# Whole GNN layer as a hand-synchronised five-engine kernel: layer norm, hi/lo float32r feature matmuls, masked attention aggregation over eight row groups, gated epilogue

A Trainium2 kernel in raw Bass, reviewed for correctness before it was run.

## The reference

~~~python
import numpy as np
import jax
import jax.numpy as jnp
def _softmax(x, axis=-1):
    return jax.nn.softmax(x, axis=axis)
def _gelu(x):
    return jax.nn.gelu(x, approximate=True)
def _silu(x):
    return jax.nn.silu(x)
def _sigmoid(x):
    return jax.nn.sigmoid(x)
def _layernorm(x, axis=-1, eps=1e-05):
    m = jnp.mean(x, axis=axis, keepdims=True)
    v = jnp.var(x, axis=axis, keepdims=True)
    return (x - m) / jnp.sqrt(v + eps)
def _scatter_add(tgt, idx, src, axis=0):
    return tgt.at[idx].add(src)
def _segment_sum(src, seg, n):
    return jax.ops.segment_sum(src, seg, n)
kernel_name = 'mk_adj_preln_d1_adj_r2_63244f'
def setup_inputs(seed: int=0):
    np.random.seed(seed)
    _w = jnp.asarray
    def _rec_inputs():
        import jax
        import jax.numpy as jnp
        _gk = jax.random.key(seed)
        x = -0.0005963 + 1.001 * jax.random.normal(jax.random.fold_in(_gk, 1), (4096, 256), jnp.float32)
        _w = (1.0 + jnp.arange(4096, dtype=jnp.float32)) ** (-0.5)
        _w = _w / _w.mean()
        _pij = jnp.clip(0.00195312 * _w[:, None] * _w[None, :], 0.0, 1.0)
        _a = jax.random.uniform(jax.random.fold_in(_gk, 2), (4096, 4096)) < _pij
        _af = _a.astype(jnp.float32)
        adj = _af
        return (x, adj)
    x, adj = _rec_inputs()
    def _L0_gnn_setup():
        import jax, jax.numpy as jnp
        import numpy as np
        N = 3072
        D_IN = 256
        D_OUT = 256
        DENSITY = 0.005
        key = jax.random.key(seed)
        ks = jax.random.split(key, 12)
        x = jax.random.normal(ks[0], (N, D_IN), dtype=jnp.float32)
        adj_a = (jax.random.uniform(ks[1], (N, N)) < DENSITY).astype(jnp.float32)
        adj_b = (jax.random.uniform(ks[2], (N, N)) < DENSITY).astype(jnp.float32)
        W_sa = jax.random.normal(ks[3], (D_IN, D_OUT), dtype=jnp.float32) * (1.414 / np.sqrt(D_IN + D_OUT))
        a_sa = jax.random.normal(ks[4], (1, 2 * D_OUT), dtype=jnp.float32) * (1.414 / np.sqrt(1 + 2 * D_OUT))
        stdv = 1.0 / np.sqrt(D_OUT)
        W_gcnb = jax.random.uniform(ks[5], (D_IN, D_OUT), minval=-stdv, maxval=stdv, dtype=jnp.float32)
        b_gcnb = jax.random.uniform(ks[6], (D_OUT,), minval=-stdv, maxval=stdv, dtype=jnp.float32)
        s = 1.0 / np.sqrt(2 * D_IN)
        Wa = jax.random.uniform(ks[7], (1, 2 * D_IN), minval=-s, maxval=s, dtype=jnp.float32)
        ba = jax.random.uniform(ks[8], (1,), minval=-s, maxval=s, dtype=jnp.float32)
        Wb = jax.random.uniform(ks[9], (1, 2 * D_IN), minval=-s, maxval=s, dtype=jnp.float32)
        bb = jax.random.uniform(ks[10], (1,), minval=-s, maxval=s, dtype=jnp.float32)
        return {'x': x, 'adj_a': adj_a, 'adj_b': adj_b, 'W_sa': W_sa, 'a_sa': a_sa, 'W_gcnb': W_gcnb, 'b_gcnb': b_gcnb, 'Wa': Wa, 'ba': ba, 'Wb': Wb, 'bb': bb}
    _L0_gnn_all = _L0_gnn_setup()
    _L0_gnn_in = {k: v for k, v in _L0_gnn_all.items() if k in ('W_sa', 'a_sa', 'W_gcnb', 'b_gcnb', 'Wa', 'ba', 'Wb', 'bb')}
    del _L0_gnn_all
    return {'x': x, 'adj': adj, 'L0_gnn_W_sa': _L0_gnn_in['W_sa'], 'L0_gnn_a_sa': _L0_gnn_in['a_sa'], 'L0_gnn_W_gcnb': _L0_gnn_in['W_gcnb'], 'L0_gnn_b_gcnb': _L0_gnn_in['b_gcnb'], 'L0_gnn_Wa': _L0_gnn_in['Wa'], 'L0_gnn_ba': _L0_gnn_in['ba'], 'L0_gnn_Wb': _L0_gnn_in['Wb'], 'L0_gnn_bb': _L0_gnn_in['bb']}
def reference(x, adj, L0_gnn_W_sa, L0_gnn_a_sa, L0_gnn_W_gcnb, L0_gnn_b_gcnb, L0_gnn_Wa, L0_gnn_ba, L0_gnn_Wb, L0_gnn_bb):
    import jax
    import jax.numpy as jnp
    def _L0_gnn_ref(x, adj_a, adj_b, W_sa, a_sa, W_gcnb, b_gcnb, Wa, ba, Wb, bb):
        import jax, jax.numpy as jnp
        import numpy as np
        N = 3072
        D_IN = 256
        D_OUT = 256
        DENSITY = 0.005
        type_sum_a = adj_a @ x
        type_sum_b = adj_b @ x
        attn_a = jax.nn.sigmoid(jnp.concatenate([type_sum_a, x], axis=1) @ Wa.T + ba)
        attn_b = jax.nn.sigmoid(jnp.concatenate([type_sum_b, x], axis=1) @ Wb.T + bb)
        h = x @ W_sa
        Hd = h.shape[1]
        s_left = h @ a_sa[0, :Hd]
        s_right = h @ a_sa[0, Hd:]
        scores = s_left[:, None] + s_right[None, :]
        e = jnp.where(adj_a != 0, jnp.exp(-jax.nn.leaky_relu(scores, 0.01)), 0.0)
        attn = e / (jnp.sum(e, axis=1, keepdims=True) + 1e-05)
        x_a = attn @ h
        x_b = adj_b @ (x @ W_gcnb) + b_gcnb
        return jax.nn.sigmoid(attn_a * x_a + attn_b * x_b)
    h = jnp.maximum(_layernorm(x, axis=-1), 0.0)
    x = x + _L0_gnn_ref(h, adj, adj, L0_gnn_W_sa, L0_gnn_a_sa, L0_gnn_W_gcnb, L0_gnn_b_gcnb, L0_gnn_Wa, L0_gnn_ba, L0_gnn_Wb, L0_gnn_bb)
    return x
_drawn_inputs = setup_inputs
def setup_inputs(seed=0):
    import zlib
    import numpy as np
    out = dict(_drawn_inputs(seed))
    spreads = {}
    factors = {'L0_gnn_a_sa': 8.0, 'L0_gnn_b_gcnb': 8.0, 'L0_gnn_Wa': 4.358}
    for name, (base, spread) in spreads.items():
        noise = np.random.default_rng([zlib.crc32(name.encode()), seed]).standard_normal(out[name].shape)
        drawn = base * np.exp(spread * noise) if base else spread * noise
        out[name] = jnp.asarray(drawn.astype(out[name].dtype))
    for name, factor in factors.items():
        out[name] = (out[name] * factor).astype(out[name].dtype)
    return out
~~~

## The kernel

A first version; none has passed the check yet.

The kernel computes relu(layernorm(x)), multiplies it by both weight matrices and the score and gate vectors in one pass, and keeps the results on chip as float32r high and low parts. It then streams the transposed adjacency in 128-by-512 units, builds the unnormalised attention weights as min(exp(-0.99 l - r), exp(-0.01 r)) times the mask, and accumulates the plain and weighted sums in all eight PSUM banks. Rings of four, per-engine loops and counting semaphores overlap the DMA, the mask copy, the exp, the split, the matmuls and the epilogue of the previous group.

~~~python
from contextlib import ExitStack
import numpy as np
import concourse.bass as bass
from concourse import mybir
F32 = mybir.dt.float32
F32R = mybir.dt.float32r
ALU = mybir.AluOpType
ACT = mybir.ActivationFunctionType
AX_X = mybir.AxisListType.X
P = 128
GB = 4
GW = GB * P
SLOPE = 0.01
LN_EPS = 1e-5
DEN_EPS = 1e-5
RING = 4
def build(nc, x, adjt, w_sa, a_sa, w_gcn, b_gcn, w_a, b_a, w_b, b_b, out):
    N, D = x.shape
    NB = N // P
    NG = N // GW
    KC = D // P
    WC = D + 4
    MC = D + 2
    LEAD = 7
    PLEAD = 12
    assert NB % RING == 0 and NB > 2 * PLEAD - RING and D == 2 * P
    sl_dram = nc.dram_tensor("sl_scratch", [NB, P], F32, kind="Internal").ap()
    with ExitStack() as top:
        def sem(name):
            return top.enter_context(nc.semaphore(name))
        def sbuf(stack, name, shape, dt):
            return stack.enter_context(nc.sbuf_tensor(name, shape, dt))
        def psum(stack, name, shape, dt):
            return stack.enter_context(nc.psum_tensor(name, shape, dt))
        feat_hi = sbuf(top, "feat_hi", [P, NB, 2, WC], F32R)
        feat_lo = sbuf(top, "feat_lo", [P, NB, 2, WC], F32R)
        raw = sbuf(top, "raw", [P, RING, GW], F32)
        mask = sbuf(top, "mask", [P, RING, GW], F32R)
        node = sbuf(top, "node", [P, NB, 4], F32)
        neg_r = sbuf(top, "neg_r", [P, NB], F32)
        cap = sbuf(top, "cap", [P, NB], F32)
        cfac = sbuf(top, "cfac", [P, NB], F32)
        bias_bc = sbuf(top, "bias_bc", [P, D], F32)
        gate_b = sbuf(top, "gate_b", [P, 2], F32)
        pa = ExitStack()
        xin = sbuf(pa, "xin", [P, 4, D], F32)
        xn = sbuf(pa, "xn", [P, 2, D], F32)
        xt_hi = sbuf(pa, "xt_hi", [P, 2, KC, P], F32R)
        xt_lo = sbuf(pa, "xt_lo", [P, 2, KC, P], F32R)
        wraw = sbuf(pa, "wraw", [P, KC, 2, WC], F32)
        w_hi = sbuf(pa, "w_hi", [P, KC, 2, WC], F32R)
        w_lo = sbuf(pa, "w_lo", [P, KC, 2, WC], F32R)
        a_bc = sbuf(pa, "a_bc", [P, 2, D], F32)
        wprod = sbuf(pa, "wprod", [P, KC, 2, D], F32)
        ident = sbuf(pa, "ident", [P, P], F32)
        stats = sbuf(pa, "stats", [P, 4, 6], F32)
        mv = sbuf(pa, "mv", [P, 4, 2], F32)
        half = sbuf(pa, "half", [P, 1], F32)
        veps = sbuf(pa, "veps", [P, 4], F32)
        rstd = sbuf(pa, "rstd", [P, 4], F32)
        mr = sbuf(pa, "mr", [P, 4], F32)
        nmr = sbuf(pa, "nmr", [P, 4], F32)
        lcol = sbuf(pa, "lcol", [P, NB], F32)
        lrow = sbuf(pa, "lrow", [NB, P], F32)
        pt = psum(pa, "pt", [P, 2, 512], F32)
        pf = psum(pa, "pf", [P, 2, 2, 512], F32)
        pl = psum(pa, "pl", [P, 512], F32)
        pa.close()
        lbc = sbuf(top, "lbc", [P, NG, GW], F32)
        e = sbuf(top, "e", [P, RING, GW], F32)
        g_hi = sbuf(top, "g_hi", [P, RING, GW], F32R)
        g_lo = sbuf(top, "g_lo", [P, RING, GW], F32R)
        stage = sbuf(top, "stage", [P, GB, 2, WC], F32)
        xres = sbuf(top, "xres", [P, GB, D], F32)
        z = sbuf(top, "z", [P, GB, 2], F32)
        ez = sbuf(top, "ez", [P, GB, 2], F32)
        ez1 = sbuf(top, "ez1", [P, GB, 2], F32)
        gate = sbuf(top, "gate", [P, GB, 2], F32)
        dn = sbuf(top, "dn", [P, GB], F32)
        dn1 = sbuf(top, "dn1", [P, GB], F32)
        rdn = sbuf(top, "rdn", [P, GB], F32)
        crdn = sbuf(top, "crdn", [P, GB], F32)
        ca = sbuf(top, "ca", [P, GB], F32)
        acc = psum(top, "acc", [P, GB, 2, 512], F32)
        w_in = sem("w_in")
        x_in = [sem("x_in0"), sem("x_in1")]
        const_done = sem("const_done")
        w_zero = sem("w_zero")
        w_step = sem("w_step")
        w_ready = sem("w_ready")
        stat_done = sem("stat_done")
        mv_done = sem("mv_done")
        pow_step = sem("pow_step")
        xn_done = sem("xn_done")
        xt_done = sem("xt_done")
        xhi_done = sem("xhi_done")
        xlo_done = sem("xlo_done")
        feat_done = sem("feat_done")
        fhi_done = sem("fhi_done")
        flo_done = sem("flo_done")
        node_step = sem("node_step")
        node_fac = sem("node_fac")
        l_turned = sem("l_turned")
        l_row = sem("l_row")
        l_stored = sem("l_stored")
        l_in = sem("l_in")
        l_in_rest = sem("l_in_rest")
        adj_in = [sem("adj_in0"), sem("adj_in1")]
        mask_done = sem("mask_done")
        exp_done = sem("exp_done")
        g_done = sem("g_done")
        ghi_done = sem("ghi_done")
        glo_done = sem("glo_done")
        mm_done = sem("mm_done")
        acc_done = sem("acc_done")
        acc_free = sem("acc_free")
        gate_step = sem("gate_step")
        gate_exp = sem("gate_exp")
        ep_step = sem("ep_step")
        tanh_done = sem("tanh_done")
        sig_done = sem("sig_done")
        fin_done = sem("fin_done")
        res_in = sem("res_in")
        out_done = sem("out_done")
        always = sem("always")
        def apart(eng):
            eng.wait_ge(always, 0)
        block = top.enter_context(nc.Block())
        xb = x.rearrange("(b p) d -> p b d", p=P)
        ob = out.rearrange("(b p) d -> p b d", p=P)
        adj_v = adjt.rearrange("u p i -> p u i")
        @block.sync
        def _(sp):
            for bank, w in ((0, w_sa), (1, w_gcn)):
                sp.dma_start(wraw[:, :, bank, 0:D], w.rearrange("(c p) n -> p c n", p=P)).then_inc(w_in, 16)
            sp.dma_start(a_bc[:, :, :].rearrange("p c n -> p (c n)"), a_sa.to_broadcast((P, 2 * D))).then_inc(w_in, 16)
            def load_x(b, s):
                sp.dma_start(xin[:, s:s + 2, :], xb[:, bass.ds(b, 2), :]).then_inc(x_in[s // 2], 16)
            load_x(0, 0)
            load_x(2, 2)
            with nc.allow_non_contiguous_dma(reason="four columns of 256 floats"):
                for col, w in ((0, w_a), (1, w_b)):
                    wv = w.rearrange("o (h c p) -> p (o h) c", p=P, c=KC)
                    for c in range(KC):
                        sp.dma_start(wraw[:, c, 1, D + col:D + col + 1], wv[:, 0:1, c]).then_inc(w_in, 16)
                        sp.dma_start(wraw[:, c, 0, D + 2 + col:D + 3 + col], wv[:, 1:2, c]).then_inc(w_in, 16)
            sp.dma_start(bias_bc[:, :], b_gcn.rearrange("(o n) -> o n", o=1).to_broadcast((P, D))).then_inc(w_in, 16)
            sp.dma_start(gate_b[:, 0:1], b_a.rearrange("(o n) -> o n", o=1).to_broadcast((P, 1))).then_inc(w_in, 16)
            sp.dma_start(gate_b[:, 1:2], b_b.rearrange("(o n) -> o n", o=1).to_broadcast((P, 1))).then_inc(w_in, 16)
            def load_adj(u, s):
                sp.dma_start(raw[:, s:s + 2, :], adj_v[:, bass.ds(u, 2), :]).then_inc(adj_in[s // 2], 16)
            load_adj(0, 0)
            load_adj(2, 2)
            with sp.Fori(1, NB // 4) as m:
                for s in (0, 2):
                    sp.wait_ge(xn_done, m * 4 + (s - 2))
                    load_x(m * 4 + s, s)
            sp.wait_ge(l_row, 1)
            sp.dma_start(sl_dram, lrow[:, :]).then_inc(l_stored, 16)
            sp.wait_ge(l_stored, 16)
            l_flat = sl_dram.rearrange("(o b) p -> o (b p)", o=1)
            lbc_f = lbc[:, :, :].rearrange("p g i -> p (g i)")
            sp.dma_start(lbc_f[:, 0:GW], l_flat[:, 0:GW].to_broadcast((P, GW))).then_inc(l_in, 16)
            sp.dma_start(lbc_f[:, GW:N], l_flat[:, GW:N].to_broadcast((P, N - GW))).then_inc(l_in_rest, 16)
            sp.dma_start(xres[:, :, :], xb[:, 0:GB, :]).then_inc(res_in, 16)
            def adj_body(u):
                for s in (0, 2):
                    sp.wait_ge(mask_done, u + (s - 2))
                    load_adj(u + s, s)
            with sp.Fori(1, NB // 4) as m:
                adj_body(m * 4)
            with sp.Fori(0, NG - 1) as g:
                for q in range(PLEAD // 4 + 1):
                    adj_body(g * NB + (NB + 4 * q))
                sp.wait_ge(fin_done, g + 1)
                sp.dma_start(ob[:, bass.ds(g * GB, GB), :], xres[:, :, :]).then_inc(out_done, 16)
                sp.wait_ge(out_done, g * 16 + 16)
                sp.dma_start(xres[:, :, :], xb[:, bass.ds(g * GB + GB, GB), :]).then_inc(res_in, 16)
                with sp.Fori(PLEAD // 4 + 1, NB // 4) as m:
                    adj_body(g * NB + m * 4 + NB)
            sp.wait_ge(fin_done, NG)
            sp.dma_start(ob[:, (NG - 1) * GB:NG * GB, :], xres[:, :, :]).then_inc(out_done, 16)
            sp.wait_ge(out_done, NG * 16)
        @block.gpsimd
        def _(pool):
            pool.memset(ident[:, :], 0.0).then_inc(const_done, 1)
            pool.memset(wraw[:, :, 1, D + 2:WC], 0.0).then_inc(w_zero, 1)
            pool.memset(half[:, :], -0.5).then_inc(const_done, 1)
            pool.wait_ge(const_done, 2)
            pool.affine_select(out=ident[:, :], in_=ident[:, :], compare_op=ALU.not_equal, fill=1.0,
                               base=0, pattern=[[-1, P]], channel_multiplier=1).then_inc(const_done, 1)
            def to_rstd(b, s):
                pool.wait_ge(mv_done, b + 1)
                apart(pool)
                pool.tensor_scalar(veps[:, s:s + 1], mv[:, s, 1:2], LN_EPS, None, ALU.add).then_inc(pow_step, 1)
                pool.wait_ge(pow_step, b * 4 + 1)
                pool.tensor_tensor(rstd[:, s:s + 1], veps[:, s:s + 1], half[:, :], ALU.pow).then_inc(pow_step, 1)
                pool.wait_ge(pow_step, b * 4 + 2)
                pool.tensor_tensor(mr[:, s:s + 1], mv[:, s, 0:1], rstd[:, s:s + 1], ALU.mult).then_inc(pow_step, 1)
                pool.wait_ge(pow_step, b * 4 + 3)
                apart(pool)
                pool.tensor_scalar(nmr[:, s:s + 1], mr[:, s:s + 1], -1.0, None, ALU.mult).then_inc(pow_step, 1)
            for b in range(4):
                to_rstd(b, b)
            with pool.Fori(1, NB // 4) as m:
                for s in range(4):
                    pool.wait_ge(xn_done, m * 4 + (s - 3))
                    to_rstd(m * 4 + s, s)
            def to_mask(n, s, first=False):
                if s % 2 == 0:
                    pool.wait_ge(adj_in[s // 2], n * 4 + (16 - 4 * s))
                if not first:
                    pool.wait_ge(mm_done, n - (RING - 1))
                apart(pool)
                pool.tensor_copy(mask[:, s, :], raw[:, s, :]).then_inc(mask_done, 1)
            for n in range(RING):
                to_mask(n, n, True)
            with pool.Fori(1, PLEAD // 4) as m:
                for s in range(4):
                    to_mask(m * 4 + s, s)
            def finish(g):
                pool.wait_ge(tanh_done, g + 1)
                t = stage[:, :, 0, 0:D]
                apart(pool)
                pool.tensor_scalar(t, t, 0.5, 0.5, ALU.mult, ALU.add).then_inc(sig_done, 1)
                pool.wait_ge(sig_done, g + 1)
                pool.wait_ge(res_in, g * 16 + 16)
                pool.tensor_tensor(xres[:, :, :], t, xres[:, :, :], ALU.add).then_inc(fin_done, 1)
            with pool.Fori(0, NG - 1) as g:
                with pool.Fori(PLEAD // 4, NB // 4 + PLEAD // 4) as m:
                    for s in range(4):
                        to_mask(g * NB + m * 4 + s, s)
                finish(g)
            with pool.Fori(PLEAD // 4, NB // 4) as m:
                for s in range(4):
                    to_mask(m * 4 + ((NG - 1) * NB + s), s)
            finish(NG - 1)
        @block.scalar
        def _(act):
            def norm(b, s):
                act.wait_ge(pow_step, b * 4 + 4)
                if not (isinstance(b, int) and b < 2):
                    act.wait_ge(xt_done, b - 1)
                apart(act)
                act.activation(xn[:, s % 2, :], xin[:, s, :], ACT.Identity, bias=nmr[:, s:s + 1],
                               scale=rstd[:, s:s + 1]).then_inc(xn_done, 1)
            def split_x(b, s):
                act.wait_ge(xt_done, b + 1)
                if not (isinstance(b, int) and b < 2):
                    act.wait_ge(feat_done, b - 1)
                act.activation(xt_hi[:, s % 2, :, :], pt[:, s % 2, 0:D].rearrange("p (c n) -> p c n", c=KC),
                               ACT.Relu).then_inc(xhi_done, 1)
            def split_feat(b, s):
                act.wait_ge(feat_done, b + 1)
                apart(act)
                act.activation(feat_hi[:, bass.ds(b, 1), :, :].rearrange("p b t n -> p (b t) n"),
                               pf[:, s % 2, :, 0:WC], ACT.Copy).then_inc(fhi_done, 1)
            norm(0, 0)
            norm(1, 1)
            split_x(0, 0)
            norm(2, 2)
            split_x(1, 1)
            split_feat(0, 0)
            with act.Fori(0, NB // 4 - 1) as m:
                for c in range(1, 5):
                    norm(m * 4 + (c + 2), (c + 2) % 4)
                    split_x(m * 4 + (c + 1), (c + 1) % 4)
                    split_feat(m * 4 + c, c % 4)
            for b in range(NB - 3, NB):
                if b + 2 < NB:
                    norm(b + 2, (b + 2) % 4)
                if b + 1 < NB:
                    split_x(b + 1, (b + 1) % 4)
                split_feat(b, b % 4)
            act.wait_ge(node_step, 1)
            act.activation(cap[:, :], node[:, :, 1], ACT.Exp, scale=-SLOPE).then_inc(node_fac, 1)
            act.activation(cfac[:, :], node[:, :, 0], ACT.Exp, scale=-SLOPE).then_inc(node_fac, 1)
            act.wait_ge(l_turned, 1)
            act.activation(lrow[:, :], pl[0:NB, 0:P], ACT.Copy).then_inc(l_row, 1)
            def to_exp(n, g, j, s, first=False):
                if not first:
                    act.wait_ge(glo_done, n - (RING - 1))
                apart(act)
                act.activation(e[:, s, :], lbc[:, bass.ds(g, 1), :].rearrange("p g i -> p (g i)"), ACT.Exp,
                               bias=neg_r[:, bass.ds(j, 1)], scale=-(1.0 - SLOPE)).then_inc(exp_done, 1)
            def to_hi(n, s, first=False):
                act.wait_ge(g_done, n + 1)
                if not first:
                    act.wait_ge(mm_done, n - (RING - 1))
                act.activation(g_hi[:, s, :], e[:, s, :], ACT.Copy).then_inc(ghi_done, 1)
            def unit(g, j, s):
                n = g * NB + j
                to_exp(n, g, j, s, first=isinstance(n, int) and n < RING)
                if isinstance(n, int):
                    if n:
                        to_hi(n - 1, (s - 1) % RING, first=n - 1 < RING)
                else:
                    to_hi(n - 1, (s - 1) % RING)
            def move_sums(g):
                act.wait_ge(fin_done, g)
                for ib in range(GB):
                    if ib < GB - 1:
                        act.wait_ge(acc_done, g * (GB - 1) + (ib + 1))
                    else:
                        act.wait_ge(mm_done, g * NB + NB)
                    act.activation(stage[:, ib, :, 0:MC], acc[:, ib, :, 0:MC], ACT.Copy).then_inc(acc_free, 1)
                act.wait_ge(gate_step, g * 8 + 1)
                act.activation(ez[:, :, :], z[:, :, :], ACT.Exp, scale=-1.0).then_inc(gate_exp, 1)
            def last_sigmoid(g):
                act.wait_ge(ep_step, g * (3 * GB) + 3 * GB)
                t = stage[:, :, 0, 0:D]
                act.activation(t, t, ACT.Tanh, scale=0.5).then_inc(tanh_done, 1)
            act.wait_ge(l_in, 16)
            act.wait_ge(node_step, 2)
            for j in range(LEAD):
                unit(0, j, j % RING)
            act.wait_ge(l_in_rest, 16)
            with act.Fori(0, NG - 1) as g:
                with act.Fori(0, (NB - 1 - LEAD) // 4) as m:
                    for c in range(4):
                        unit(g, m * 4 + (LEAD + c), (LEAD + c) % RING)
                unit(g, NB - 1, (NB - 1) % RING)
                for j in range(3):
                    unit(g + 1, j, j)
                move_sums(g)
                for j in range(3, LEAD):
                    unit(g + 1, j, j % RING)
                last_sigmoid(g)
            with act.Fori(0, (NB - 1 - LEAD) // 4) as m:
                for c in range(4):
                    unit(NG - 1, m * 4 + (LEAD + c), (LEAD + c) % RING)
            unit(NG - 1, NB - 1, (NB - 1) % RING)
            to_hi(NG * NB - 1, RING - 1)
            move_sums(NG - 1)
            last_sigmoid(NG - 1)
        @block.vector
        def _(dve):
            dve.wait_ge(w_in, 16 * (6 + 4 * KC))
            for i in range(2):
                dve.tensor_tensor(wprod[:, :, i, :], wraw[:, :, 0, 0:D],
                                  a_bc[:, i:i + 1, :].to_broadcast((P, KC, D)), ALU.mult).then_inc(w_step, 1)
            dve.wait_ge(w_step, 2)
            dve.tensor_reduce(out=wraw[:, :, 0, D:D + 2], in_=wprod[:, :, :, :], axis=AX_X, op=ALU.add).then_inc(w_step, 1)
            dve.wait_ge(w_step, 3)
            dve.wait_ge(w_zero, 1)
            dve.tensor_copy(w_hi[:, :, :, :], wraw[:, :, :, :]).then_inc(w_step, 1)
            dve.wait_ge(w_step, 4)
            flat = "p c t n -> p (c t n)"
            dve.tensor_tensor(w_lo[:, :, :, :].rearrange(flat), wraw[:, :, :, :].rearrange(flat),
                              w_hi[:, :, :, :].bitcast(F32).rearrange(flat), ALU.subtract).then_inc(w_ready, 1)
            def stat(b, s):
                if s % 2 == 0:
                    dve.wait_ge(x_in[s // 2], b * 4 + (16 - 4 * s))
                if not (isinstance(b, int) and b < 4):
                    dve.wait_ge(pow_step, b * 4 - 12)
                dve.bn_stats(stats[:, s, :], xin[:, s, :]).then_inc(stat_done, 1)
                dve.wait_ge(stat_done, b + 1)
                apart(dve)
                dve.bn_aggr(mv[:, s, :], stats[:, s, :]).then_inc(mv_done, 1)
            def rest_x(b, s):
                dve.wait_ge(xhi_done, b + 1)
                dve.scalar_tensor_tensor(
                    out=xt_lo[:, s % 2, :, :].rearrange("p c n -> p (c n)"), in0=pt[:, s % 2, 0:D], scalar=0.0,
                    in1=xt_hi[:, s % 2, :, :].bitcast(F32).rearrange("p c n -> p (c n)"),
                    op0=ALU.max, op1=ALU.subtract).then_inc(xlo_done, 1)
            def rest_feat(b, s):
                dve.wait_ge(fhi_done, b + 1)
                dve.tensor_tensor(feat_lo[:, bass.ds(b, 1), :, :].rearrange("p b t n -> p (b t) n"),
                                  pf[:, s % 2, :, 0:WC],
                                  feat_hi[:, bass.ds(b, 1), :, :].bitcast(F32).rearrange("p b t n -> p (b t) n"),
                                  ALU.subtract).then_inc(flo_done, 1)
            for b in range(3):
                stat(b, b)
            rest_x(0, 0)
            stat(3, 3)
            rest_x(1, 1)
            rest_feat(0, 0)
            with dve.Fori(0, NB // 4 - 1) as m:
                for c in range(1, 5):
                    stat(m * 4 + (c + 3), (c + 3) % 4)
                    rest_x(m * 4 + (c + 1), (c + 1) % 4)
                    rest_feat(m * 4 + c, c % 4)
            for b in range(NB - 3, NB):
                if b + 1 < NB:
                    rest_x(b + 1, (b + 1) % 4)
                rest_feat(b, b % 4)
            dve.wait_ge(flo_done, NB)
            dve.tensor_tensor(node[:, :, :], feat_hi[:, :, 0, D:WC].bitcast(F32), feat_lo[:, :, 0, D:WC].bitcast(F32),
                              ALU.add).then_inc(node_step, 1)
            dve.wait_ge(node_step, 1)
            dve.tensor_scalar(neg_r[:, :], node[:, :, 1], -1.0, None, ALU.mult).then_inc(node_step, 1)
            dve.tensor_copy(lcol[:, :], node[:, :, 0]).then_inc(node_step, 1)
            dve.memset(feat_hi[:, :, 0, D:D + 1].bitcast(F32), 1.0).then_inc(node_step, 1)
            dve.memset(feat_hi[:, :, 0, D + 1:D + 2].bitcast(F32), 0.0).then_inc(node_step, 1)
            dve.memset(feat_lo[:, :, 0, D:D + 2].bitcast(F32), 0.0).then_inc(node_step, 1)
            dve.tensor_tensor(node[:, :, 2:4], node[:, :, 2:4],
                              gate_b[:, :].rearrange("p (o c) -> p o c", o=1).to_broadcast((P, NB, 2)), ALU.add).then_inc(node_step, 1)
            def to_g(n, j, s):
                dve.wait_ge(exp_done, n + 1)
                dve.wait_ge(mask_done, n + 1)
                dve.scalar_tensor_tensor(out=e[:, s, :], in0=e[:, s, :], scalar=cap[:, bass.ds(j, 1)],
                                         in1=mask[:, s, :].bitcast(F32), op0=ALU.min, op1=ALU.mult).then_inc(g_done, 1)
            def to_lo(n, s):
                dve.wait_ge(ghi_done, n + 1)
                dve.tensor_tensor(g_lo[:, s, :], e[:, s, :], g_hi[:, s, :].bitcast(F32), ALU.subtract).then_inc(glo_done, 1)
            def unit(g, j, s):
                n = g * NB + j
                to_g(n, j, s)
                if not isinstance(n, int) or n:
                    to_lo(n - 1, (s - 1) % RING)
            def small_steps(g):
                k = g * 8
                dve.wait_ge(acc_free, g * GB + 2 * GB)
                rows = bass.ds(g * GB, GB)
                dve.tensor_tensor(z[:, :, :], stage[:, :, 1, D:D + 2], node[:, rows, 2:4], ALU.add).then_inc(gate_step, 1)
                dve.tensor_tensor(dn[:, :], stage[:, :, 0, D], cfac[:, rows], ALU.mult).then_inc(gate_step, 1)
                dve.wait_ge(gate_step, k + 2)
                dve.tensor_scalar(dn1[:, :], dn[:, :], DEN_EPS, None, ALU.add).then_inc(gate_step, 1)
                dve.wait_ge(gate_step, k + 3)
                dve.reciprocal(rdn[:, :], dn1[:, :]).then_inc(gate_step, 1)
                dve.wait_ge(gate_step, k + 4)
                dve.tensor_tensor(crdn[:, :], rdn[:, :], cfac[:, rows], ALU.mult).then_inc(gate_step, 1)
                dve.wait_ge(gate_exp, g + 1)
                dve.tensor_scalar(ez1[:, :, :], ez[:, :, :], 1.0, None, ALU.add).then_inc(gate_step, 1)
                dve.wait_ge(gate_step, k + 6)
                dve.reciprocal(gate[:, :, :], ez1[:, :, :]).then_inc(gate_step, 1)
                dve.wait_ge(gate_step, k + 7)
                dve.tensor_tensor(ca[:, :], crdn[:, :], gate[:, :, 0], ALU.mult).then_inc(gate_step, 1)
            def wide_steps(g, ib):
                k = g * (3 * GB) + 3 * ib
                v = stage[:, ib, 1, 0:D]
                dve.tensor_tensor(v, v, bias_bc[:, :], ALU.add).then_inc(ep_step, 1)
                dve.wait_ge(ep_step, k + 1)
                dve.tensor_scalar(v, v, gate[:, ib, 1:2], None, ALU.mult).then_inc(ep_step, 1)
                dve.wait_ge(ep_step, k + 2)
                if ib == 0:
                    dve.wait_ge(gate_step, g * 8 + 8)
                y = stage[:, ib, 0, 0:D]
                dve.scalar_tensor_tensor(out=y, in0=y, scalar=ca[:, ib:ib + 1], in1=v,
                                         op0=ALU.mult, op1=ALU.add).then_inc(ep_step, 1)
            dve.wait_ge(node_fac, 2)
            dve.wait_ge(node_step, 7)
            for j in range(LEAD):
                unit(0, j, j % RING)
            with dve.Fori(0, NG - 1) as g:
                with dve.Fori(0, (NB - 1 - LEAD) // 4) as m:
                    for c in range(4):
                        unit(g, m * 4 + (LEAD + c), (LEAD + c) % RING)
                unit(g, NB - 1, (NB - 1) % RING)
                for j in range(3):
                    unit(g + 1, j, j)
                small_steps(g)
                for j in range(3, LEAD):
                    unit(g + 1, j, j % RING)
                    wide_steps(g, j - 3)
            with dve.Fori(0, (NB - 1 - LEAD) // 4) as m:
                for c in range(4):
                    unit(NG - 1, m * 4 + (LEAD + c), (LEAD + c) % RING)
            unit(NG - 1, NB - 1, (NB - 1) % RING)
            to_lo(NG * NB - 1, RING - 1)
            small_steps(NG - 1)
            for ib in range(GB):
                wide_steps(NG - 1, ib)
        @block.tensor
        def _(pe):
            def turn(b, s):
                pe.wait_ge(xn_done, b + 1)
                if not (isinstance(b, int) and b < 2):
                    pe.wait_ge(xlo_done, b - 1)
                for c in range(KC):
                    mm = pe.transpose(pt[:, s % 2, c * P:(c + 1) * P], xn[:, s % 2, c * P:(c + 1) * P], ident[:, :])
                mm.then_inc(xt_done, 1)
            def features(b, s):
                pe.wait_ge(xlo_done, b + 1)
                if not (isinstance(b, int) and b < 2):
                    pe.wait_ge(flo_done, b - 1)
                for t in range(2):
                    parts = [(xa, wa, c) for c in range(KC) for xa, wa in ((xt_hi, w_hi), (xt_hi, w_lo), (xt_lo, w_hi))]
                    for i, (xa, wa, c) in enumerate(parts):
                        mm = pe.matmul(pf[:, s % 2, t, 0:WC], xa[:, s % 2, c, :], wa[:, c, t, :],
                                       start=(i == 0), stop=(i == len(parts) - 1))
                mm.then_inc(feat_done, 1)
            pe.wait_ge(const_done, 3)
            turn(0, 0)
            pe.wait_ge(w_ready, 1)
            turn(1, 1)
            features(0, 0)
            with pe.Fori(0, NB // 4 - 1) as m:
                for c in range(1, 5):
                    turn(m * 4 + (c + 1), (c + 1) % 4)
                    features(m * 4 + c, c % 4)
            for b in range(NB - 3, NB):
                if b + 1 < NB:
                    turn(b + 1, (b + 1) % 4)
                features(b, b % 4)
            pe.wait_ge(node_step, 3)
            pe.transpose(pl[0:NB, 0:P], lcol[:, :], ident[:, :]).then_inc(l_turned, 1)
            def unit(g, j, s, first=False, last=False):
                n = g * NB + j
                pe.wait_ge(mask_done, n + 1)
                pe.wait_ge(glo_done, n + 1)
                def part(f, t):
                    return f[:, bass.ds(j, 1), t, 0:MC].rearrange("p b n -> p (b n)")
                for ib in range(GB):
                    cols = slice(ib * P, (ib + 1) * P)
                    if first:
                        pe.wait_ge(acc_free, g * GB + (ib + 1))
                    for i, (lhs, f) in enumerate(((mask, feat_hi), (mask, feat_lo))):
                        mm = pe.matmul(acc[:, ib, 1, 0:MC], lhs[:, s, cols], part(f, 1),
                                       start=(first and i == 0), stop=(last and i == 1))
                    for i, (lhs, f) in enumerate(((g_hi, feat_hi), (g_hi, feat_lo), (g_lo, feat_hi))):
                        mm = pe.matmul(acc[:, ib, 0, 0:MC], lhs[:, s, cols], part(f, 0),
                                       start=(first and i == 0), stop=(last and i == 2))
                    if last and ib < GB - 1:
                        mm.then_inc(acc_done, 1)
                mm.then_inc(mm_done, 1)
            pe.wait_ge(node_step, 7)
            pe.wait_ge(l_row, 1)
            with pe.Fori(0, NG) as g:
                unit(g, 0, 0, first=True)
                for j in range(1, 3):
                    unit(g, j, j)
                with pe.Fori(0, (NB - 4) // 4) as m:
                    for c in range(4):
                        unit(g, m * 4 + (c + 3), (c + 3) % RING)
                unit(g, NB - 1, RING - 1, last=True)
_INS = ["x", "adjt", "w_sa", "a_sa", "w_gcn", "b_gcn", "w_a", "b_a", "w_b", "b_b"]
def kernel(x, adj, L0_gnn_W_sa, L0_gnn_a_sa, L0_gnn_W_gcnb, L0_gnn_b_gcnb, L0_gnn_Wa, L0_gnn_ba, L0_gnn_Wb, L0_gnn_bb):
    import concourse.bacc as _bacc
    from concourse.bass_utils import run_bass_kernel_spmd as _run
    n = x.shape[0]
    adjt = np.asarray(adj).reshape(n // GW, GW, n // P, P).transpose(0, 2, 3, 1).reshape(-1, P, GW)
    values = [x, adjt, L0_gnn_W_sa, L0_gnn_a_sa, L0_gnn_W_gcnb, L0_gnn_b_gcnb, L0_gnn_Wa, L0_gnn_ba, L0_gnn_Wb, L0_gnn_bb]
    nc = _bacc.Bacc("TRN2", target_bir_lowering=False, num_devices=1)
    arrays, args = {}, []
    for name, v in zip(_INS, values):
        a = np.ascontiguousarray(v)
        arrays[f"in_{name}"] = a
        args.append(nc.dram_tensor(f"in_{name}", a.shape, mybir.dt.from_np(a.dtype), kind="ExternalInput").ap())
    args.append(nc.dram_tensor("out_0", (n, x.shape[1]), F32, kind="ExternalOutput").ap())
    build(nc, *args)
    r = _run(nc, [arrays], core_ids=[0])
    return r.results[0]["out_0"]
~~~

## The check

The check is the build for the chip, then a run in the instruction-level simulator with its race detector on. The run must end, and the outputs must be finite and agree with the reference within bounds. The ways it can end:

A. it passes
B. a data race: two accesses to the same memory (SBUF, PSUM or DRAM) that nothing orders, a PSUM bank conflict among them
C. a semaphore race: a wait that different increments can meet, or an increment or clear that is not ordered with a wait and can change what the wait sees
D. deadlock or hang: instructions wait on each other for ever, whether the build finds the cycle, the simulator stops, or the run times out
E. NaN or inf turns up in an output or on the way
F. wrong values: finite, but they differ from the reference by more than the check allows
G. a read of memory that was never written or still holds another tile's data, or an access out of bounds
H. the build refuses the kernel: no space, an operand or instruction that the hardware rules do not allow, or a check of the builder such as low-precision accumulation
I. the chip stops the program with an error

## The review, before the run

**Space.** With D=256, NB=32 and NG=8, the permanent tensors take about 151,400 bytes per partition. The tensors opened after `pa.close()` take about 53,600 bytes. The total of about 205,000 is under the roughly 208 KiB usable figure in the Trainium skill, "SBUF — State Buffer". Phase A uses seven PSUM banks and `acc` uses all eight.

**Reused memory.** `lbc`, `e` and `g_hi` lie over `xin` through `lrow`. SP writes `lbc` after `l_row` and `l_stored`. ACT writes `e` and `g_hi` after `l_turned` and `l_in`. PE takes `acc` after `node_step` 7 and `l_row`. The old readers are all behind these waits.

**Phase A counts.** `w_in` receives 6+8=14 DMAs, and the wait is 16*14. The `x_in` wait `b * 4 + (16 - 4 * s)` is 16(m+1) for b=4m+s. `load_x` waits for 4m+s-2 norms, which is exactly the slot pair's last use. The `stats`, `mv`, `rstd`, `xn`, `xt_*`, `pt` and `pf` reuse waits each name the block that last used the slot. The interleaved order of the five engines makes progress through all 32 blocks.

**Mask and adjacency ring.** `mask_done` and `mm_done` at n-3 free the right slots. SP loads through unit 32g+47 before it waits on `fin_done`. Pool needs only 32g+43 before `finish(g)`, so that pair does not lock.

**Layout and arithmetic.** The host transpose gives [neighbour p, row i] per unit, which matches lhsT. The factorisation of exp(-leaky) is right, and the ones column yields the row sum. Rows without edges give 0 times a finite factor. Score magnitudes stay far below exp overflow.

**PSUM accumulation.** Each of the eight groups owns one bank, 258 columns wide. `start` is set only on the first matmul of unit 0, as the has_written rules in the Trainium skill, "PSUM — Partial Sum Buffer", require.

**Handover of `acc` (least trusted).** PE's first unit of each group runs `pe.wait_ge(acc_free, g * GB + (ib + 1))`. The only increment of `acc_free` in the program is in `move_sums`: `act.activation(stage[:, ib, :, 0:MC], acc[:, ib, :, 0:MC], ACT.Copy).then_inc(acc_free, 1)`.

At g=0, ib=0, PE waits for `acc_free` >= 1 while the count is 0. `move_sums(0)` is what would raise it, but it first waits on `acc_done` >= 1. PE signals that only in unit (0, NB-1), behind the blocked wait.

DVE's `dve.wait_ge(acc_free, g * GB + 2 * GB)` asks for 8 after group 0, when `move_sums` would have given only 4. Both waits assume four initial credits for the empty accumulators. No line on ACT, DVE, Pool or SP gives those credits, and `sem("acc_free")` sets no starting value.

The stall then spreads:
- `mm_done` stays 0.
- Pool stops at mask unit 4, which needs `mm_done` >= 1.
- ACT stops at `to_hi(4)`, which has the same need.
- DVE stops in `to_lo(4)`, waiting for `ghi_done` 5.
- SP stops in the adjacency loop, waiting on `mask_done`.

No engine can break the cycle.

**What could fail earlier.** The build might refuse an operand. Candidates are the `memset` of `feat_hi` through a float32 bitcast when it later feeds a float32r matmul, and Pool's `tensor_tensor` with `ALU.pow`. A detector coarser than exact bytes could flag DVE writing `node[:, :, 2:4]` while ACT reads columns 0 and 1. Those bytes are disjoint, so this is unlikely.

Chances: A 1%, B 4%, C 1%, D 82%, E 1%, F 1%, G 1%, H 8%, I 1%.

Forecast: D.

## The result

The version deadlocked.

~~~text
DeadlockException: Deadlock detected!
simulate(): machine quiescent with 17 timeline(s) still parked — deadlock:
  core 0 I-1245: parked on SemWait { wait: SyncWait { sync_type: semaphore, id: 126, ant_name: Some("mask_done"), wait_mode: sem_ge_imm, wait_value: Some(5), wait_reg: None }, receive_overhead_ns: 7 }
  core 0 I-1247: parked on DeviceAcquire { device: Engine { engine: DVE, component: WAIT_STAGE }, role: OTHER, parts: DeviceParts { mask: 65535, mode: 0 } }
  core 0 I-1249: parked on DeviceAcquire { device: Engine { engine: DVE, component: WAIT_STAGE }, role: OTHER, parts: DeviceParts { mask: 65535, mode: 0 } }
  core 0 I-1774: parked on DeviceAcquire { device: Engine { engine: PE, component: WAIT_STAGE }, role: OTHER, parts: DeviceParts { mask: 65535, mode: 0 } }
  core 0 I-1774: parked on SemWait { wait: SyncWait { sync_type: semaphore, id: 133, ant_name: Some("acc_free"), wait_mode: sem_ge_reg, wait_value: None, wait_reg: Some("PE_tmp_1771") }, receive_overhead_ns: 29 }
  core 0 I-1775: parked on DeviceAcquire { device: Engine { engine: PE, component: WAIT_STAGE }, role: OTHER, parts: DeviceParts { mask: 65535, mode: 0 } }
  core 0 I-1776: parked on DeviceAcquire { device: Engine { engine: PE, component: WAIT_STAGE }, role: OTHER, parts: DeviceParts { mask: 65535, mode: 0 } }
  core 0 I-1777: parked on DeviceAcquire { device: Engine { engine: PE, component: WAIT_STAGE }, role: OTHER, parts: DeviceParts { mask: 65535, mode: 0 } }
  core 0 I-1778: parked on DeviceAcquire { device: Engine { engine: PE, component: WAIT_STAGE }, role: OTHER, parts: DeviceParts { mask: 65535, mode: 0 } }
  core 0 I-1780: parked on DeviceAcquire { device: Engine { engine: PE, component: WAIT_STAGE }, role: OTHER, parts: DeviceParts { mask: 65535, mode: 0 } }
  core 0 I-2082: parked on SemWait { wait: SyncWait { sync_type: semaphore, id: 126, ant_name: Some("mask_done"), wait_mode: sem_ge_reg, wait_value: None, wait_reg: Some("SP_tmp_108") }, receive_overhead_ns: 0 }
  core 0 I-428: parked on SemWait { wait: SyncWait { sync_type: semaphore, id: 131, ant_name: Some("mm_done"), wait_mode: sem_ge_reg, wait_value: None, wait_reg: Some("Pool_tmp_425") }, receive_overhead_ns: 8 }
  core 0 I-730: parked on SemWait { wait: SyncWait { sync_type: semaphore, id: 128, ant_name: Some("g_done"), wait_mode: sem_ge_imm, wait_value: Some(5), wait_reg: None }, receive_overhead_ns: 4 }
  Core 0: PE waits for ACT, ACT waits for DVE, DVE waits for PL, PL waits for PE.
  The program has branches, so an instruction said to be still to come may never run.
[cut]
~~~

## The repair

A later version passed the same check. Against the failing version:

~~~diff
--- before.py
+++ after.py
@@ -13,6 +13,7 @@
 SLOPE = 0.01
 LN_EPS = 1e-5
 DEN_EPS = 1e-5
+Z_MIN = -88.0
 RING = 4
 def build(nc, x, adjt, w_sa, a_sa, w_gcn, b_gcn, w_a, b_a, w_b, b_b, out):
     N, D = x.shape
@@ -73,6 +74,7 @@
         stage = sbuf(top, "stage", [P, GB, 2, WC], F32)
         xres = sbuf(top, "xres", [P, GB, D], F32)
         z = sbuf(top, "z", [P, GB, 2], F32)
+        zc = sbuf(top, "zc", [P, GB, 2], F32)
         ez = sbuf(top, "ez", [P, GB, 2], F32)
         ez1 = sbuf(top, "ez1", [P, GB, 2], F32)
         gate = sbuf(top, "gate", [P, GB, 2], F32)
@@ -101,7 +103,6 @@
         node_step = sem("node_step")
         node_fac = sem("node_fac")
         l_turned = sem("l_turned")
-        l_row = sem("l_row")
         l_stored = sem("l_stored")
         l_in = sem("l_in")
         l_in_rest = sem("l_in_rest")
@@ -122,9 +123,9 @@
         fin_done = sem("fin_done")
         res_in = sem("res_in")
         out_done = sem("out_done")
-        always = sem("always")
+        passed = {nc.scalar.engine: sem("act_passed"), nc.vector.engine: sem("dve_passed"), nc.gpsimd.engine: sem("pool_passed")}
         def apart(eng):
-            eng.wait_ge(always, 0)
+            eng.sem_inc(passed[eng.engine], 1)
         block = top.enter_context(nc.Block())
         xb = x.rearrange("(b p) d -> p b d", p=P)
         ob = out.rearrange("(b p) d -> p b d", p=P)
@@ -155,7 +156,7 @@
                 for s in (0, 2):
                     sp.wait_ge(xn_done, m * 4 + (s - 2))
                     load_x(m * 4 + s, s)
-            sp.wait_ge(l_row, 1)
+            sp.wait_ge(acc_free, GB)
             sp.dma_start(sl_dram, lrow[:, :]).then_inc(l_stored, 16)
             sp.wait_ge(l_stored, 16)
             l_flat = sl_dram.rearrange("(o b) p -> o (b p)", o=1)
@@ -276,7 +277,7 @@
             act.activation(cap[:, :], node[:, :, 1], ACT.Exp, scale=-SLOPE).then_inc(node_fac, 1)
             act.activation(cfac[:, :], node[:, :, 0], ACT.Exp, scale=-SLOPE).then_inc(node_fac, 1)
             act.wait_ge(l_turned, 1)
-            act.activation(lrow[:, :], pl[0:NB, 0:P], ACT.Copy).then_inc(l_row, 1)
+            act.activation(lrow[:, :], pl[0:NB, 0:P], ACT.Copy).then_inc(acc_free, GB)
             def to_exp(n, g, j, s, first=False):
                 if not first:
                     act.wait_ge(glo_done, n - (RING - 1))
@@ -304,8 +305,8 @@
                     else:
                         act.wait_ge(mm_done, g * NB + NB)
                     act.activation(stage[:, ib, :, 0:MC], acc[:, ib, :, 0:MC], ACT.Copy).then_inc(acc_free, 1)
-                act.wait_ge(gate_step, g * 8 + 1)
-                act.activation(ez[:, :, :], z[:, :, :], ACT.Exp, scale=-1.0).then_inc(gate_exp, 1)
+                act.wait_ge(gate_step, g * 9 + 3)
+                act.activation(ez[:, :, :], zc[:, :, :], ACT.Exp, scale=-1.0).then_inc(gate_exp, 1)
             def last_sigmoid(g):
                 act.wait_ge(ep_step, g * (3 * GB) + 3 * GB)
                 t = stage[:, :, 0, 0:D]
@@ -409,22 +410,24 @@
                 if not isinstance(n, int) or n:
                     to_lo(n - 1, (s - 1) % RING)
             def small_steps(g):
-                k = g * 8
+                k = g * 9
                 dve.wait_ge(acc_free, g * GB + 2 * GB)
                 rows = bass.ds(g * GB, GB)
                 dve.tensor_tensor(z[:, :, :], stage[:, :, 1, D:D + 2], node[:, rows, 2:4], ALU.add).then_inc(gate_step, 1)
                 dve.tensor_tensor(dn[:, :], stage[:, :, 0, D], cfac[:, rows], ALU.mult).then_inc(gate_step, 1)
+                dve.wait_ge(gate_step, k + 1)
+                dve.tensor_scalar(zc[:, :, :], z[:, :, :], Z_MIN, None, ALU.max).then_inc(gate_step, 1)
                 dve.wait_ge(gate_step, k + 2)
                 dve.tensor_scalar(dn1[:, :], dn[:, :], DEN_EPS, None, ALU.add).then_inc(gate_step, 1)
-                dve.wait_ge(gate_step, k + 3)
+                dve.wait_ge(gate_step, k + 4)
                 dve.reciprocal(rdn[:, :], dn1[:, :]).then_inc(gate_step, 1)
-                dve.wait_ge(gate_step, k + 4)
+                dve.wait_ge(gate_step, k + 5)
                 dve.tensor_tensor(crdn[:, :], rdn[:, :], cfac[:, rows], ALU.mult).then_inc(gate_step, 1)
                 dve.wait_ge(gate_exp, g + 1)
                 dve.tensor_scalar(ez1[:, :, :], ez[:, :, :], 1.0, None, ALU.add).then_inc(gate_step, 1)
-                dve.wait_ge(gate_step, k + 6)
+                dve.wait_ge(gate_step, k + 7)
                 dve.reciprocal(gate[:, :, :], ez1[:, :, :]).then_inc(gate_step, 1)
-                dve.wait_ge(gate_step, k + 7)
+                dve.wait_ge(gate_step, k + 8)
                 dve.tensor_tensor(ca[:, :], crdn[:, :], gate[:, :, 0], ALU.mult).then_inc(gate_step, 1)
             def wide_steps(g, ib):
                 k = g * (3 * GB) + 3 * ib
@@ -434,7 +437,7 @@
                 dve.tensor_scalar(v, v, gate[:, ib, 1:2], None, ALU.mult).then_inc(ep_step, 1)
                 dve.wait_ge(ep_step, k + 2)
                 if ib == 0:
-                    dve.wait_ge(gate_step, g * 8 + 8)
+                    dve.wait_ge(gate_step, g * 9 + 9)
                 y = stage[:, ib, 0, 0:D]
                 dve.scalar_tensor_tensor(out=y, in0=y, scalar=ca[:, ib:ib + 1], in1=v,
                                          op0=ALU.mult, op1=ALU.add).then_inc(ep_step, 1)
@@ -515,7 +518,6 @@
                         mm.then_inc(acc_done, 1)
                 mm.then_inc(mm_done, 1)
             pe.wait_ge(node_step, 7)
-            pe.wait_ge(l_row, 1)
             with pe.Fori(0, NG) as g:
                 unit(g, 0, 0, first=True)
                 for j in range(1, 3):
~~~

## Which parts matter

Each of these was run through the same check:

- only the part of the repair at lines 16 to 76 (from `RING = 4`) of the failing version: deadlocked, as before
- only the part of the repair at lines 158 to 279 (from `sp.wait_ge(l_row, 1)`) of the failing version: deadlocked, as before
- only the part of the repair at lines 437 to 518 (from `dve.wait_ge(gate_step, g * 8 + 8)`) of the failing version: deadlocked, as before
- the repair without its part at lines 104 to 127 (from `l_row = sem("l_row")`) of the failing version: passed the check
- the repair without its part at lines 307 to 412 (from `act.wait_ge(gate_step, g * 8 + 1)`) of the failing version: produced NaN or inf ("NonfiniteError: dt.float32@z_set:[[8, 128], [1, 8]]_acted has 1 nonfinite elements, 0.09765625%")
- the repair without its part at lines 417 to 427 (from `dve.wait_ge(gate_step, k + 2)`) of the failing version: read memory that it had not written, or went out of bounds ("RuntimeError: Attempt to read data for sbuf tensor zc (id: 42) accessed memory that's uninitialized")

## Why

**The fault.** `acc_free` counts accumulator bank pairs (one pair per `ib`) that PE may overwrite, and nothing grants the first four. PE asks for them in `pe.wait_ge(acc_free, g * GB + (ib + 1))`. The only increment is ACT's copy in `move_sums`, `.then_inc(acc_free, 1)`.

**Code order.** The waiter stands at PE's first unit of group 0, first bank pair, where the wait is for 1 and the count is 0. The holder, `move_sums(0)`, stands on ACT after all 32 units of group 0 and three of group 1. After a `fin_done` wait that 0 meets, it also waits for `acc_done` >= 1, which PE signals only in unit (0, 31), behind its blocked wait. So neither side can move.

**How the tool's message comes about.** With PE stopped, `mm_done` stays 0.
- Pool has copied four masks. For unit 4 it needs `mm_done` >= 4 - 3 = 1.
- DVE is in `to_g(4)`, which needs `mask_done` >= 5. The tool shows this wait parked; by the code the count is 4.
- ACT has issued the exp of unit 5 and is in `to_hi(4)`, whose first wait is `g_done` >= 5, also as printed.
- SP passes its waits for 2 and 4 and stops at 8 - 2 = 6 on `mask_done`.

That is the tool's "PE waits for ACT, ACT waits for DVE, DVE waits for PL, PL waits for PE."

**What removes it.** `.then_inc(acc_free, GB)` on the `lrow` copy supplies the four credits, and PE's `pe.wait_ge(l_row, 1)` is deleted. For g >= 1, the wait of group g, pair ib, is for 4g + ib + 1 = 4 + 4(g - 1) + ib + 1, which is now met exactly by the previous group's copy of that pair. DVE's `g * GB + 2 * GB` equals 4 + 4(g + 1). The credit is given after ACT has read `pl`, so it also replaces the order that `l_row` gave before `acc` reuses that memory. This is a cure, not a silenced check.

The two edits are needed together. The part at lines 158 to 279 alone still deadlocks: by the code, nothing increments `l_row`, yet PE still waits for it. The part at lines 437 to 518 alone deletes that wait but grants no credit.

**A second fault behind the first.** The repair without its part at lines 307 to 412 takes exp of -z unclamped, and the run reports one nonfinite element. `Z_MIN`, `zc` and the `ALU.max` step keep that exponential finite. The stride of nine on `gate_step` counts the added step. Without the part at lines 417 to 427, `zc` is never written, and the run says so. None of this concerns the deadlock.

**Unrelated lines.** The change of `apart` from waiting on `always` to incrementing `passed`, and the removal of the unused `l_row` semaphore, are not needed to pass this check: the repair without lines 104 to 127 passed.

**Not settled.** The three deadlocking partial runs print no parked waits, so what is said above of two of them is read from the code. Which group holds the overflowing z is not shown. The nonfinite run also keeps the stride of eight in ACT's `gate_step` wait and in DVE's `k` against nine increments per group, so it does not test the clamp alone. The two deadlock edits alone on the failing version were not run; the nonfinite result suggests that they would meet the overflow next.

## On a chip

The kernel would very likely hang on a chip too, because the lack of the four increments is in the program itself, and PE's wait cannot be met if the semaphore starts at zero; no line of the code gives it another starting value. This rests on the code and on the Trainium skill, "Debugging Trainium Hangs", which lists unsatisfiable semaphore waits as a cause of hangs; no chip run is shown.

## The review in hindsight

The review was right. The deciding step was to list every increment of `acc_free`, find only the one in `move_sums`, and put the count 0 against the first wait for 1. It also noticed that DVE's `g * GB + 2 * GB` assumes the same four missing credits, which told an absent initial grant apart from a wrong wait value.

Two places of the spreading stall were misplaced. It put ACT at the `mm_done` wait of `to_hi(4)`, but `act.wait_ge(g_done, n + 1)` comes before that and is where ACT parked. It put DVE in `to_lo(4)` on `ghi_done` 5, but DVE stopped earlier, in `to_g(4)`, on `mask_done` 5. Reading the waits of each helper in order, with `mask_done` at 4, would have shown both.

It also wrote "Score magnitudes stay far below exp overflow" and left the other exponential alone. `act.activation(ez[:, :, :], z[:, :, :], ACT.Exp, scale=-1.0)` takes a gate logit summed over a whole adjacency row, with `L0_gnn_Wa` scaled by 4.358. A partial run of the repair without the clamp reported a nonfinite element in its result.

## What to carry to other kernels

For every semaphore that counts free buffers, write its value at the first wait of trip 0 and name the instruction that raised it there. A wait of the form g * K + i + 1 on a buffer that starts empty needs K credits that do not depend on anything behind that wait in trip 0. Where the memory held something else before, check that every last reader and writer of that, on each engine, is ordered before the first reuse; here the credits cover ACT's read of `pl`, and PE's `node_step` wait stays for the rest. When a wait moves to another semaphore, move the increment and replace every old wait in the same change, and check that the order each old wait gave is kept: either half alone still deadlocked here. A deadlock can hide later faults, so bound each exponential's argument separately.
